# A change to a kernel

A Trainium2 kernel in raw Bass for eight cores. Each change is traced through the code before it is run; then its result is given, and at the end why.

## The kernel

This version passes the check below. Parts that the changes do not touch are left out, as marked.

~~~python
from contextlib import ExitStack
import numpy as np
import concourse.bass as bass
from concourse import mybir
F32 = mybir.dt.float32
BF16 = mybir.dt.bfloat16
ALU = mybir.AluOpType
ACT = mybir.ActivationFunctionType
AX = mybir.AxisListType
CORES = 8
B, H, W, C = 1, 56, 56, 64
N = H * W
P = 128
def on_chip(nc, ctx, signals, stage):
    def buffer(name, shape, dt=F32):
        return ctx.enter_context(nc.sbuf_tensor(f"{stage}_{name}", shape, dt))
    def semaphore(name):
        return signals.enter_context(nc.semaphore(f"{stage}_{name}"))
    return buffer, semaphore, ctx.enter_context(nc.psum_tensor(f"{stage}_banks", [P, 8, 512], F32))
# ... lines 20 to 35 left out
def nonlocal_stage(nc, signals, x, w_theta, b_theta, w_phi, b_phi, w_g, b_g, w_out, b_out, identity, ident, tokens, later):
# ... lines 37 to 74 left out
    S_BANKS, SIDE_BANKS = (0, 1, 2), (3, 4, 5)
# ... lines 76 to 82 left out
    with ExitStack() as ctx:
        sb, sem, ps = on_chip(nc, ctx, signals, "nl")
# ... lines 85 to 117 left out
        def _(pe):
# ... lines 119 to 191 left out
            def values(n):
                c, u = n // PAIRS, n % PAIRS
                pe.wait_ge(probs_ready, tile_of(c, pair(u)[-1]) + 1)
                if n == 0:
                    pe.wait_ge(act_out, emptied(AT["G", 1])[1])
                if u == 0 and c < 2:
                    free(6 + c)
                if u == 0 and c >= 2:
                    pe.wait_ge(y_ready, c - 1)
                for m in pair(u):
                    r = 64 * (m % 2)
                    mm = pe.matmul(ps[r:r + A, 6 + c % 2, 0:NQ], g[0:KT[m], m, :], probs[0:KT[m], tile_of(c, m) % 4, :], start=(m < 2), stop=(m >= NK - 2))
                mm.then_inc(pv_done, 1)
# ... lines 205 to 212 left out
            at = len(early)
            for n in range(UNITS + 1):
                jobs = list(range(at, at + len(beside[n])))
                at += len(jobs)
# ... lines 217 to 222 left out
                if n < UNITS:
                    values(n)
# ... lines 225 to 227 left out
        def _(act):
# ... lines 229 to 259 left out
            at = len(early)
            for n in range(UNITS + 1):
# ... lines 262 to 269 left out
                if n:
                    for _ in beside[n - 1]:
                        side_job(at)
                        at += 1
            for _ in beside[UNITS]:
                side_job(at)
                at += 1
        @block.vector
        def _(dve):
# ... lines 279 to 290 left out
            def side_job(n):
                what, m = JOBS[n]
                if what == "A":
                    c, kc, t = m
                    dve.wait_ge(side_mm, n + 1)
                    dve.tensor_reduce(part[:, t, kc:kc + 1], ps[0:TT, BANK[n], 0:NQ], AX.X, ALU.max).then_inc(dve_out, 1)
# ... lines 297 to 301 left out
            def maxima(c):
                STEPS = 5
                dve.tensor_reduce(nmax[:, :], part[:, :, :], AX.X, ALU.max, negate=True).then_inc(nmax_step, 1)
# ... lines 305 to 320 left out
            def tokens_out(c, n):
# ... lines 322 to 326 left out
                dve.tensor_tensor(o[:, ts, :], pt[:, :, 0:C], rec[:, ts].unsqueeze(2).broadcast_to([P, PER, C]), ALU.mult).then_inc(dve_out, 1)
# ... lines 328 to 331 left out
            at = len(early)
            for n in range(UNITS + 1):
# ... lines 334 to 337 left out
                for _ in beside[n]:
                    side_job(at)
                    at += 1
# ... lines 341 to 345 left out
def triangle_stage(nc, signals, tokens, turned_or_nodes, k):
    HEADS, DK = 8, 8
    HH = HEADS // 2
# ... lines 349 to 355 left out
    GR = 4
# ... lines 357 to 366 left out
    FI = (8, IIS - 8)
# ... lines 368 to 371 left out
    DP = DK // 2
    DH = DK // 2
    PITCH = 2 * DK
# ... lines 375 to 378 left out
    V_BANKS, S_BANKS = (0, 1, 6, 7), (2, 3, 4, 5)
# ... lines 380 to 384 left out
    GT = T2 // 2
# ... lines 386 to 390 left out
    with ExitStack() as ctx:
        sb, sem, ps = on_chip(nc, ctx, signals, "tri")
# ... lines 393 to 397 left out
        TURNED, WV = N, UI * DH * W
        area = sb("area", [P, max(2 * TURNED + WB * WV, HH * N)])
        E = area[:, 0:2 * TURNED].rearrange("p (b i l) -> p b i l", b=2, l=W)
# ... lines 401 to 407 left out
        wv_ = area[:, 2 * TURNED:2 * TURNED + WB * WV].rearrange("p (b i d l) -> p b i d l", b=WB, i=UI, d=DH)
        pool_wv = third.rearrange("p (b i d l) -> p b i d l", b=POOL_WB, i=UI, d=DH)
        v2_near = ps[:, V2_BANK, 0:DK * W].rearrange("p (d l) -> p d l", l=W)
        sums = [ps[:, SUM_BANK, 0:FI[f] * W] for f in range(2)]
# ... lines 412 to 422 left out
        X = third.rearrange("p (k n t c) -> p k n t c", k=2, n=2, c=C)[:, :, 0]
# ... lines 424 to 442 left out
        PREP_BANK = [(V_BANKS + S_BANKS)[n % 8] if n < FIRST_V else V_BANKS[(n - FIRST_V) % 4] for n in range(len(PREP))]
# ... lines 444 to 480 left out
        def _(pe):
# ... lines 482 to 550 left out
            def sums_over_j(p, f):
                if 2 * p + f:
                    pe.wait_ge(rsum_done, 2 * p + f)
                for g in range(GR):
                    mm = pe.matmul(ps[32 * g:32 * g + 32, SUM_BANK, 0:FI[f] * W], ones[:, :], shifted(E[:, p % 2, 0, :], (FIRST_II[f] * GR + g) * W, [[GR * W, FI[f]], [1, W]]), start=True, stop=True)
# ... lines 556 to 558 left out
            for p in range(HH):
# ... lines 560 to 562 left out
                for u in range(UNITS):
# ... lines 564 to 571 left out
                    for r in range(2):
                        bank, n, per = out_at(2 * ub + r)
                        for dp in range(DH // 2):
                            for g in range(GR):
                                d2 = dh * (DH // 2) + dp
                                at = DK + p % 2 * V1S + ((GR * (2 * ub + r) + g) * DP + d2) * PITCH - 2 * d2
                                mm = pe.matmul(ps[32 * g:32 * g + 2 * DK, bank, 0:2 * per * W].rearrange("p (e x) -> p e x", e=2)[:, :, n * W:(n + 1) * W],
                                               v1s_[:, at:at + 2 * DK], products[:, GR * r + g, 2 * dp:2 * dp + 2, :], start=(n == 0 and d2 == 0), stop=(n == per - 1 and d2 == DP - 1))
# ... lines 580 to 592 left out
            for n in range(4):
                if n % 2 == 0:
                    pe.wait_ge(wo_out, n + 2)
                for t in range(GT * n, GT * n + GT):
                    mm = pe.transpose(ps[0:TT, 2 + n, (t - GT * n) * C:(t - GT * n + 1) * C], yT[0:C, t * TT:(t + 1) * TT], ident[0:C, 0:C])
# ... lines 598 to 613 left out
            for h_ in range(2):
# ... lines 615 to 621 left out
                for n in (2 * h_, 2 * h_ + 1):
                    for t in range(GT * n, GT * n + GT):
                        mm = pe.matmul(ps[0:TT, 2 + n, (t - GT * n) * C:(t - GT * n + 1) * C], hid[:, t * TT:(t + 1) * TT], w2[:, :], start=True, stop=True)
                    mm.then_inc(f_mm, 1)
        def scaled_copy(engine, e, dst, src, scale):
            return engine.activation(dst, src, ACT.Copy, scale=scale) if e == "act" else engine.tensor_scalar(dst, src, scale, None, ALU.mult)
        def plain_copy(engine, e, dst, src):
            return engine.activation(dst, src, ACT.Copy) if e == "act" else engine.tensor_copy(dst, src)
        def keys_queries(engine, e, values_out=None):
# ... lines 631 to 648 left out
        def turns_out(engine, e, p, tl):
            engine.wait_ge(t_mm, p * NTL + tl + 1)
            for s in range(2):
                ins = plain_copy(engine, e, E[64 * s:64 * s + 64, p % 2, :, TL * tl:TL * tl + TL], ps[0:JP, t_bank(p, tl), :].rearrange("p (l s n) -> p s n l", l=TL, s=2)[:, s, 0:H, :])
            ins.then_inc(t_by[e], 1)
        @block.scalar
        def _(act):
# ... lines 656 to 684 left out
            def first_guess(p, f):
                act.wait_ge(sum_mm, 2 * p + f + 1)
                act.activation(guess[p][:, FC[f]], sums[f], ACT.Ln).then_inc(log_done, 1)
# ... lines 688 to 757 left out
        def weighted(engine, p, u, values):
            ub, dh = u // 2, u % 2
            for at in buffer_before(p, u):
                engine.wait_ge(used, at)
            e = E[:, p % 2, UI * ub:UI * ub + UI, :].unsqueeze(2).broadcast_to([P, UI, DH, W])
            v = values[:, DH * dh:DH * dh + DH, :].unsqueeze(1).broadcast_to([P, UI, DH, W])
            return engine.tensor_tensor(buffer_of(p, u), e, v, ALU.mult)
# ... lines 765 to 778 left out
        def _(dve):
# ... lines 780 to 798 left out
            def reciprocals(p, f):
                n = 2 * p + f + 1
                dve.wait_ge(guessed, n)
                dve.tensor_tensor(sums[f], sums[f], guess[p][:, FC[f]], ALU.mult).then_inc(newton, 1)
                dve.wait_ge(newton, n)
                dve.scalar_tensor_tensor(rsum[p][:, FC[f]], sums[f], 2.0, guess[p][:, FC[f]], ALU.subtract, ALU.mult).then_inc(rsum_done, 1)
            def heads_out(p, f):
# ... lines 806 to 808 left out
                dve.scalar_tensor_tensor(even, even, evenodd[:, 0:1], to, ALU.mult, ALU.add).then_inc(joined, 1)
                dve.wait_ge(joined, n)
                dve.wait_ge(rsum_done, n)
                dve.scalar_tensor_tensor(to, even, -1.0, by_bank(rsum[p], f), ALU.mult, ALU.mult).then_inc(half_done, 1)
# ... lines 813 to 839 left out
            def spread(src, dst, half_):
                ts = HALVES[half_]
                dve.wait_ge(ln, steps)
                step(dve.tensor_reduce(stat[:, 0, ts], src[:, ts, :], AX.X, ALU.add))
                dve.wait_ge(ln, steps)
                step(dve.tensor_scalar(stat[:, 1, ts], stat[:, 0, ts], -1.0 / C, None, ALU.mult))
                dve.wait_ge(ln, steps)
                dve.tensor_tensor(dst[:, ts, :], src[:, ts, :], stat[:, 1, ts].unsqueeze(2).broadcast_to([P, T2, C]), ALU.add).then_inc(centred, 1)
            def variance(half_, n):
                ts = HALVES[half_]
                dve.wait_ge(squared, 2 * n + half_ + 1)
                step(dve.tensor_reduce(stat[:, 0, ts], t1[:, ts, :], AX.X, ALU.add))
                dve.wait_ge(ln, steps)
                dve.tensor_scalar(stat[:, 2, ts], stat[:, 0, ts], 1.0 / C, EPS, ALU.mult, ALU.add).then_inc(var_ready, 1)
            def scaled(src, dst, gain, half_, n):
# ... lines 855 to 857 left out
                step(dve.scalar_tensor_tensor(t, v, -0.5, rstd, ALU.mult, ALU.mult))
                dve.wait_ge(ln, steps)
                step(dve.tensor_tensor(t, t, rstd, ALU.mult))
                dve.wait_ge(ln, steps)
                step(dve.scalar_tensor_tensor(rstd, t, 1.5, rstd, ALU.add, ALU.mult))
                dve.wait_ge(ln, steps)
                step(dve.tensor_tensor(src[:, ts, :], src[:, ts, :], stat[:, 3, ts].unsqueeze(2).broadcast_to([P, T2, C]), ALU.mult))
                dve.wait_ge(ln, steps)
                step(dve.tensor_tensor(src[:, ts, :], src[:, ts, :], rows[:, gain, :].unsqueeze(1).broadcast_to([P, T2, C]), ALU.mult))
                dve.wait_ge(ln, steps)
                return dve.tensor_tensor(dst, src[:, ts, :], rows[:, gain + 1, :].unsqueeze(1).broadcast_to([P, T2, C]), ALU.add)
            def added(dst, to, signal, n):
                ts = slice(GT * n, GT * n + GT)
                dve.wait_ge(signal, n + 1)
                step(dve.tensor_tensor(dst[:, ts, :], to[:, ts, :], ps[0:TT, 2 + n, 0:GT * C].rearrange("p (t c) -> p t c", c=C), ALU.add))
# ... lines 873 to 890 left out
            scaled(h2, X[:, 0], 3, 0, 1).then_inc(out_ready, 1)
            variance(1, 1)
            scaled(h2, X[:, 1], 3, 1, 1).then_inc(out_ready, 1)
def triangle_constants(nc, ctx, signals, a, nodes):
    DK, HH, GR = 8, 4, 4
    SCALE = 1.0 / float(DK) ** 0.5
    buffer = lambda name, shape: ctx.enter_context(nc.sbuf_tensor(f"tri_{name}", shape, F32))
    sem = lambda name: signals.enter_context(nc.semaphore(f"tri_{name}"))
# ... lines 899 to 905 left out
    w = lambda name: a["L1_conv_" + name]
    CLEARED = 5
    LOADS = 6 + 6 + 2 * GR + 3 + 2 * 2
    def load(queue):
        n = 0
        queue.wait_ge(cleared, CLEARED)
        plain = [(k["mask"][r:r + C, :], a["head_mask"]) for r in (0, C)]
        plain += [(k["evenodd"][:, :], a["even_odd"]), (k["w1"][0:C, :], w("W1")), (k["w2"][:, :], w("W2")), (k["b1c"][:, :], w("b1").unsqueeze(1))]
        for n in range(2):
            plain += [(k["wk"][0:C, n * C:(n + 1) * C], w("Wk")), (k["wq"][C:2 * C, n * C:(n + 1) * C], w("Wq"))]
            plain.append((k["wv"][n * C:(n + 1) * C, 0:C], w(("Wv1", "Wv2")[n])))
        for g in range(GR):
            for s in range(2):
                r = 32 * g + DK * s
                plain.append((k["wo"][r:r + DK, :, :], w("Wo")[s * HH * DK:(s + 1) * HH * DK, :].rearrange("(p d) c -> d p c", d=DK)))
        for n_, name in enumerate(("b2", "g_agg", "be_agg", "g_out", "be_out")):
            for r in ((0, P),) if n_ < 3 else ((0, W), (64, W)):
                plain.append((k["rows"][r[0]:r[0] + r[1], n_, :], w(name).unsqueeze(0).broadcast_to([r[1], C])))
        for dst, src in plain:
            queue.dma_start(dst, src).then_inc(loaded, 16)
        assert len(plain) == LOADS
        queue.wait_ge(loaded, 16 * LOADS)
    def clear(pool):
        for n, (dst, value) in enumerate(((k["mask"][:, :], 0.0), (wide[:, :, :], 0.0), (k["rows"][:, :, :], 0.0), (k["wo"][:, :, :], 0.0), (nodes, 0.0))):
            pool.memset(dst, value).then_inc(cleared, 1)
            pool.wait_ge(cleared, n + 1)
    def make(dve):
        dve.memset(k["ones"][:, :], 0.0).then_inc(made, 1)
        dve.wait_ge(made, 1)
        for s in range(2):
            dve.memset(k["ones"][64 * s:64 * s + 64, DK * s:DK * s + DK], 1.0)
        dve.memset(k["ones"][:, 2 * DK:32], 1.0)
        dve.wait_ge(loaded, 16 * LOADS)
        dve.tensor_tensor(k["smask"][:, :], k["mask"][:, 0:HH], k["mask"][:, HH:2 * HH], ALU.add).then_inc(made, 1)
        dve.wait_ge(made, 2)
        dve.tensor_scalar(k["smask"][:, :], k["smask"][:, :], SCALE, None, ALU.mult)
    return k, load, clear, make
def graph_stage(nc, signals, nodes, tokens, ident, k_):
    L = 4
    HEADS, DH = 8, 8
    EPS = 1e-5
    STREAMS = 2
    T2 = H // 2 // STREAMS
    ES = k_["edges"]
    E = [ES[l % 2] for l in range(L)]
    TJ = [512 // (2 * e) for e in ES]
    NJ = [-(-T2 // TJ[l % 2]) for l in range(L)]
    NS = [(n + 3) // 4 for n in NJ]
    CW = [TJ[l % 2] * 2 * E[l] for l in range(L)]
    CMAX = max(CW)
    GT = 7
    NG = T2 // GT
    PAIRS = T2 // 2
    NT_, NP_ = -(-PAIRS // 4), PAIRS
# ... lines 960 to 965 stand in the diff
    def cw(l, n):
        return tj(l, n) * 2 * E[l]
    TURNS = []
    for l in range(L):
        jobs = []
        for s_ in range(NS[l]):
            for t0 in range(0, TJ[l % 2], 2):
                nt = min(2, TJ[l % 2] - t0)
                nq = sum((4 * s_ + q) * TJ[l % 2] + t0 < T2 for q in range(4))
                jobs.append((s_, t0, nt, nq))
        TURNS.append(jobs)
    NTURN = [len(jobs) for jobs in TURNS]
    def before(per, l, k):
        return sum(STREAMS * per[m] for m in range(l)) + k * per[l]
    SJ = STREAMS * sum(NS)
    LK = STREAMS * L
    with ExitStack() as ctx:
        sb, sem, ps = on_chip(nc, ctx, signals, "gat")
        wqk_, wvp_, wlast, ablk, rows, half, one, gat, scat = (k_[n] for n in ("wqk", "wvp", "wlast", "ablk", "rows", "half", "one", "gather", "scatter"))
        xa = nodes.rearrange("p (k n t c) -> p k n t c", k=STREAMS, n=2, c=C)
        X, acc = xa[:, :, 0], xa[:, :, 1]
        xT = sb("xT", [P, STREAMS, PAIRS, P])
        xg = sb("xg", [P, 2, CMAX])
        az = sb("az", [P, ZB, CMAX])
        z = sb("z", [P, ZR, CMAX])
        smax = sb("smax", [P, STREAMS, 4, 2 * max(TJ)])
        se = sb("se", [P, STREAMS, 4, CMAX])
        sT = sb("sT", [P, STREAMS, T2, 2, HEADS])
        v2 = sb("v2", [P, STREAMS, T2, C])
        msg = sb("msg", [P, 2, GT, C])
        rs = sb("rs", [P, T2 * HEADS])
        y = sb("y", [P, T2, C])
        sq = sb("sq", [P, T2, C])
        yn = tokens.rearrange("p (k t) c -> p k t c", k=STREAMS)
        stat = sb("stat", [P, STREAMS, 4, T2])
        cleared = sem("cleared")
        spare_rows_zero = sem("spare_rows_zero")
        x_new = sem("x_new")
        xg_mm, xg_out, z_mm, az_done, expz_done, lnz_done, z_done, s_mm = (sem(n) for n in ("xg_mm", "xg_out", "z_mm", "az_done", "expz_done", "lnz_done", "z_done", "s_mm"))
        smax_done, s_sub, s_exp = sem("smax_done"), sem("s_sub"), sem("s_exp")
        turn_mm, proj_mm, xT_out, v2_out, acc_done = (sem(n) for n in ("turn_mm", "proj_mm", "xT_out", "v2_out", "acc_done"))
        st_mm, st_out, sig_mm, sig_done, v2g_mm, msg_done, agg_mm, agg_done = (
            sem(n) for n in ("st_mm", "st_out", "sig_mm", "sig_done", "v2g_mm", "msg_done", "agg_mm", "agg_done"))
        ln, root, sq_done, cent, var_ready, rstd_ready, normed, gained = (
            sem(n) for n in ("ln", "root", "sq_done", "cent", "var_ready", "rstd_ready", "normed", "gained"))
        block = ctx.enter_context(nc.Block())
        NCLEAR = 2
        xt_base = lambda l, k: (l * STREAMS + k) * NT_
        proj_base = lambda l, k: (l * STREAMS + k) * NP_ if l < L else LK * NP_ + k * NLAST
        @block.tensor
        def _(pe):
            def wait(signal, value):
                wait_for(pe, signal, value)
            def x_ready(l, k):
                if l:
                    wait(x_new, (l - 1) * STREAMS + k + 1)
            def turn(l, k, scored):
                wait(sig_done, l * STREAMS)
                for j in range(NT_):
                    if j:
                        wait(s_sub, scored)
                    for m in range(min(4, PAIRS - 4 * j)):
                        pair = X[:, k, 2 * (4 * j + m):2 * (4 * j + m) + 2, :].rearrange("p t c -> p (t c)")
                        mm = pe.transpose(ps[:, TURN_BANKS[j], m * P:(m + 1) * P], pair, ident[:, :])
                    mm.then_inc(turn_mm, 1)
            def turn_scores(l, k):
                turned, sbase = before(NTURN, l, k), before(NS, l, k)
                for j, (s_, t0, nt, nq) in enumerate(TURNS[l]):
                    wait(s_exp, sbase + s_ + 1)
                    if j:
                        wait(st_out, turned + j)
                    else:
                        wait(xT_out, xt_base(l, 1) + 1)
                        wait(sig_done, l * STREAMS + k)
                    for m in range(2 * nt):
                        mm = pe.transpose(ps[0:E[l], 7, m * P:(m + 1) * P], se[:, k, s_, (2 * t0 + m) * E[l]:(2 * t0 + m + 1) * E[l]], ident[:, :])
                    mm.then_inc(st_mm, 1)
            def front(l, k):
                g = l % 2
                base = before(NJ, l, k)
                sbase = before(NS, l, k)
# ... lines 1047 to 1059 stand in the diff
                            wait(agg_done, (l * STREAMS) * NG)
                        if l or k:
                            wait(v2_out, proj_base(l, k))
                        wait(acc_done, proj_base(l, k))
                    wait(xg_out, base + n + 1)
                    wait(z_done, base + max(n - ZB + 1, 0))
                    pe.matmul(ps[:, Z_BANKS[n % ZB], 0:cw(l, n)], wqk_[:, l, :], xg[:, n % 2, 0:cw(l, n)], start=True, stop=True).then_inc(z_mm, 1)
                def scores(s_):
                    last = min(4 * s_ + 4, NJ[l])
                    wait(z_done, base + last)
                    wait(s_sub, sbase + s_)
                    for n in range(4 * s_, last):
                        r = 32 * (n % 4)
# ... lines 1073 to 1079 stand in the diff
                    if n >= 7 and n % 4 == 3:
                        scores(n // 4 - 1)
                if l == 0 and k == 0:
                    wait(cleared, NCLEAR)
                    pe.matmul(ps[:, 6, :], ident[:, :], msg[:, :, :, :].rearrange("p b t c -> p (b t c)")[:, 0:512], start=True, stop=True).then_inc(spare_rows_zero, 1)
                scored = max((NJ[l] - 7) // 4 + 1, 0)
# ... lines 1086 to 1093 stand in the diff
                for s_ in range(scored, NS[l]):
                    scores(s_)
                wait(z_done, base + NJ[l])
                for j in range(NP_):
                    if j % 4 == 0:
                        wait(xT_out, xt_base(l, k) + j // 4 + 1)
                    if j >= ZB:
                        wait(v2_out, proj_base(l, k) + j - ZB + 1)
                    mm = pe.matmul(ps[:, Z_BANKS[j % ZB], 0:6 * C], xT[:, k, j, :], wvp_[:, l, :, :].rearrange("p t n -> p (t n)"), start=True, stop=True)
                    mm.then_inc(proj_mm, 1)
            def back(l, k):
                g = l % 2
                lk = l * STREAMS + k
                sbase = before(NS, l, k)
                turned = before(NTURN, l, k)
                if k:
                    turn_scores(l, k)
                wait(st_out, turned + NTURN[l])
                for u in range(2):
                    mm = pe.matmul(ps[64 * u:64 * u + 64, 7, 0:T2 * HEADS], scat[:, g, :], sT[:, k, :, u, :], start=True, stop=True)
                mm.then_inc(sig_mm, 1)
                wait(v2_out, (l + 1) * STREAMS * NP_)
                wait(xg_out, before(NJ, l, STREAMS - 1) + NJ[l])
# ... lines 1117 to 1135 stand in the diff
                for k in range(STREAMS):
                    back(l, k)
            for k in range(STREAMS):
                wait(x_new, (L - 1) * STREAMS + k + 1)
                turn(L, k, SJ)
                wait(xT_out, xt_base(L, k) + NT_)
                if k == 0:
                    wait(agg_done, LK * NG)
                wait(acc_done, proj_base(L, k))
                for j in range(NLAST):
                    for m in range(4 * j, min(4 * j + 4, PAIRS)):
                        mm = pe.matmul(ps[:, Z_BANKS[j], (m - 4 * j) * 2 * C:(m - 4 * j + 1) * 2 * C], xT[:, k, m, :], wlast[:, :, :].rearrange("p t n -> p (t n)"), start=True, stop=True)
                    mm.then_inc(proj_mm, 1)
        @block.scalar
        def _(act):
            act.wait_ge(cleared, NCLEAR)
            act.preload_act_table_set("natural_log_exp_and_others")
            def nodes_by_channels(l, k):
                for j in range(NT_):
                    act.wait_ge(turn_mm, xt_base(l, k) + j + 1)
                    act.activation(xT[:, k, 4 * j:min(4 * j + 4, PAIRS), :], ps[:, TURN_BANKS[j % len(TURN_BANKS)], 0:P * min(4, PAIRS - 4 * j)].rearrange("p (m n) -> p m n", n=P), ACT.Copy).then_inc(xT_out, 1)
            def scores_by_edge(l, k):
                g = l % 2
                lk = l * STREAMS + k
                turned = before(NTURN, l, k)
                for j, (s_, t0, nt, nq) in enumerate(TURNS[l]):
                    act.wait_ge(st_mm, turned + j + 1)
                    act.activation(shifted(sT[0:E[l], k, 0, 0, :], (4 * s_ * TJ[g] + t0) * 16, [[8, 2 * nt], [TJ[g] * 16, nq], [1, HEADS]]),
                                   ps[0:E[l], 7, 0:2 * nt * P].rearrange("p (m g h) -> p m g h", g=4, h=32)[:, :, 0:nq, 0:HEADS], ACT.Copy).then_inc(st_out, 1)
            def front(l, k):
                base = before(NJ, l, k)
                sbase = before(NS, l, k)
                def score_exp(s_):
                    act.wait_ge(s_sub, sbase + s_ + 1)
                    act.activation(se[:, k, s_, 0:CW[l]], se[:, k, s_, 0:CW[l]], ACT.Exp).then_inc(s_exp, 1)
                done = 0
                for n in range(NJ[l] + 1):
                    if n:
                        t = az[:, (n - 1) % ZB, 0:cw(l, n - 1)]
                        act.wait_ge(az_done, base + n)
                        act.activation(t, t, ACT.Exp, scale=-1.0).then_inc(expz_done, 1)
                    if n < NJ[l]:
                        act.wait_ge(z_mm, base + n + 1)
                        if n >= ZB:
                            act.wait_ge(z_done, base + n - ZB + 1)
                        act.activation(az[:, n % ZB, 0:cw(l, n)], ps[:, Z_BANKS[n % ZB], 0:cw(l, n)], ACT.Abs).then_inc(az_done, 1)
                    if n:
                        act.wait_ge(expz_done, base + n)
                        act.activation(t, t, ACT.Ln, bias=one[:, 0:1]).then_inc(lnz_done, 1)
                    if n >= 10 and n % 4 == 2:
                        score_exp(done)
                        done += 1
                nodes_by_channels(l, k)
                if k:
# ... lines 1190 to 1193 left out
                for j in range(NP_):
                    act.wait_ge(acc_done, (l * STREAMS + k) * NP_ + j + 1)
                    act.activation(v2[:, k, 2 * j:2 * j + 2, :], ps[:, Z_BANKS[j % ZB], 0:384].rearrange("p (m n) -> p m n", n=192)[:, :, 2 * C:3 * C], ACT.Copy).then_inc(v2_out, 1)
# ... lines 1197 to 1221 left out
        def _(pool):
            def row(n):
                return rows[:, n, :].unsqueeze(1).broadcast_to([P, T2, C])
            def layer_norm_end(n, k, gain):
                beside = k and n < LK - 1
                pool.wait_ge(cent, n + 1)
                if beside:
                    pool.tensor_tensor(sq[:, :, :], yn[:, k, :, :], yn[:, k, :, :], ALU.mult).then_inc(sq_done, 1)
                pool.tensor_tensor(X[:, k, :, :], yn[:, k, :, :], row(gain), ALU.mult).then_inc(gained, 1)
                if beside:
                    pool.wait_ge(var_ready, n + 1)
                    pool.tensor_tensor(stat[:, k, 3, :], stat[:, k, 2, :], half[:, :], ALU.pow).then_inc(rstd_ready, 1)
                pool.wait_ge(normed, n + 1)
                pool.tensor_tensor(X[:, k, :, :], X[:, k, :, :], row(gain + 1), ALU.add).then_inc(x_new, 1)
# ... lines 1236 to 1239 left out
        def _(dve):
# ... lines 1241 to 1247 left out
            def front(l, k):
                base = before(NJ, l, k)
                sbase = before(NS, l, k)
                def gathered(n):
                    dve.wait_ge(xg_mm, base + n + 1)
                    if n >= 2:
                        dve.wait_ge(z_mm, base + n - 1)
                    dve.tensor_copy(xg[:, n % 2, 0:cw(l, n)], ps[:, 2 + n % 2, 0:cw(l, n)]).then_inc(xg_out, 1)
                def softplus(n):
                    dve.wait_ge(lnz_done, base + n + 1)
                    dve.wait_ge(s_mm, sbase + max(n - ZR + 4, 0) // 4)
                    dve.scalar_tensor_tensor(z[:, n % ZR, 0:cw(l, n)], ps[:, Z_BANKS[n % ZB], 0:cw(l, n)], 0.0, az[:, n % ZB, 0:cw(l, n)], ALU.max, ALU.add).then_inc(z_done, 1)
                def less_maxima(s_):
                    m = CW[l] // E[l]
                    pt = ps[:, 6, 0:CW[l]].rearrange("p (m e) -> p m e", e=E[l])
                    dve.wait_ge(s_mm, sbase + s_ + 1)
                    dve.tensor_reduce(smax[:, k, s_, 0:m], pt, AX.X, ALU.max).then_inc(smax_done, 1)
                    dve.wait_ge(smax_done, sbase + s_ + 1)
                    dve.tensor_tensor(se[:, k, s_, 0:CW[l]].rearrange("p (m e) -> p m e", e=E[l]), pt,
                                      smax[:, k, s_, 0:m].unsqueeze(2).broadcast_to([P, m, E[l]]), ALU.subtract).then_inc(s_sub, 1)
                done = 0
                for n in range(NJ[l] + 2):
# ... lines 1270 to 1272 left out
                    if n < NJ[l]:
# ... lines 1274 to 1283 left out
                for j in range(NP_):
# ... lines 1285 to 1288 left out
                        dve.tensor_tensor(xa[:, k, :, ts, :], xa[:, k, :, ts, :], pt[:, :, 0:2 * C].rearrange("p t (n c) -> p n t c", n=2), ALU.add).then_inc(acc_done, 1)
                    else:
                        dve.tensor_tensor(X[:, k, ts, :], X[:, k, ts, :], pt[:, :, 0:C], ALU.add)
                        dve.tensor_copy(acc[:, k, ts, :], pt[:, :, C:2 * C]).then_inc(acc_done, 1)
            def norm_centre(k, n):
                nonlocal steps
                dve.wait_ge(ln, steps)
                dve.tensor_reduce(stat[:, k, 0, :], y[:, :, :], AX.X, ALU.add).then_inc(ln, 1)
                steps += 1
                dve.wait_ge(ln, steps)
                dve.tensor_scalar(stat[:, k, 1, :], stat[:, k, 0, :], -1.0 / C, None, ALU.mult).then_inc(ln, 1)
                steps += 1
                dve.wait_ge(ln, steps)
                dve.tensor_tensor(yn[:, k, :, :], y[:, :, :], each(k, 1), ALU.add).then_inc(cent, 1)
            def norm_spread(k, n):
                nonlocal steps
                dve.wait_ge(sq_done, n + 1)
                dve.tensor_reduce(stat[:, k, 0, :], sq[:, :, :], AX.X, ALU.add).then_inc(ln, 1)
                steps += 1
                dve.wait_ge(ln, steps)
                dve.tensor_scalar(stat[:, k, 2, :], stat[:, k, 0, :], 1.0 / C, EPS, ALU.mult, ALU.add).then_inc(var_ready, 1)
            def step(ins):
                nonlocal steps
                ins.then_inc(ln, 1)
                steps += 1
                dve.wait_ge(ln, steps)
            def newton(k):
                v, r, t = stat[:, k, 2, :], stat[:, k, 3, :], stat[:, k, 0, :]
                step(dve.scalar_tensor_tensor(t, v, -0.5, r, ALU.mult, ALU.mult))
                step(dve.tensor_tensor(t, t, r, ALU.mult))
                step(dve.scalar_tensor_tensor(r, t, 1.5, r, ALU.add, ALU.mult))
            def norm_scaled(k, n):
                dve.wait_ge(rstd_ready, n + 1)
                if k == 0 or n == LK - 1:
                    newton(k)
                dve.wait_ge(gained, n + 1)
                dve.tensor_tensor(X[:, k, :, :], X[:, k, :, :], each(k, 3), ALU.mult).then_inc(normed, 1)
            def last_norm_end(k):
                dve.wait_ge(rstd_ready, LK + k + 1)
                newton(k)
                step(dve.tensor_tensor(yn[:, k, :, :], yn[:, k, :, :], each(k, 3), ALU.mult))
                for n, op in ((2 * L + 1, ALU.mult), (2 * L + 2, ALU.add)):
                    step(dve.tensor_tensor(yn[:, k, :, :], yn[:, k, :, :], rows[:, n, :].unsqueeze(1).broadcast_to([P, T2, C]), op))
            def back(l, k):
                lk = l * STREAMS + k
                nonlocal steps
                def messages(n):
                    gr, u = n // 2, n % 2
                    dve.wait_ge(v2g_mm, lk * 2 * NG + n + 1)
                    if n == 0:
                        dve.wait_ge(st_out, before(NTURN, l, k) + NTURN[l])
                        dve.wait_ge(agg_mm, lk * 2 * NG)
                    if n >= 2:
                        dve.wait_ge(agg_mm, lk * 2 * NG + n - 1)
# ... lines 1343 to 1349 stand in the diff
                    ins = dve.tensor_tensor(y[:, GT * gr:GT * gr + GT, :].rearrange("p t (h d) -> p (t h) d", d=DH),
                                            ps[:, 4 + gr % 2, 0:GT * C].rearrange("p (n d) -> p n d", d=DH), r, ALU.mult)
                    ins.then_inc(agg_done, 1)
                dve.wait_ge(sig_mm, lk + 1)
                dve.tensor_scalar(rs[:, :], ps[:, 7, 0:T2 * HEADS], 1e-10, None, ALU.add).then_inc(ln, 1)
                steps += 1
                dve.wait_ge(ln, steps)
                dve.reciprocal(rs[:, :], rs[:, :]).then_inc(sig_done, 1)
                dve.wait_ge(sig_done, lk + 1)
                for n in range(2 * NG):
                    messages(n)
                    if n >= 3 and n % 2:
                        sums_out(n // 2 - 1)
                    if k == 1 and n == 1:
                        norm_spread(0, l * STREAMS)
                    if k == 1 and n == 3:
                        norm_scaled(0, l * STREAMS)
                sums_out(NG - 1)
                dve.wait_ge(agg_done, lk * NG + NG)
                dve.wait_ge(acc_done, (l * STREAMS + k + 1) * NP_)
                dve.tensor_tensor(y[:, :, :], y[:, :, :], X[:, k, :, :], ALU.add).then_inc(ln, 1)
                steps += 1
                norm_centre(k, l * STREAMS + k)
            for l in range(L):
                for k in range(STREAMS):
                    front(l, k)
                for k in range(STREAMS):
                    back(l, k)
            norm_spread(1, LK - 1)
            norm_scaled(1, LK - 1)
            for k in range(STREAMS):
                for j in range(NLAST):
                    ts = slice(8 * j, min(8 * j + 8, T2))
                    m = ts.stop - ts.start
                    dve.wait_ge(proj_mm, proj_base(L, k) + j + 1)
                    dve.tensor_tensor(acc[:, k, ts, :], acc[:, k, ts, :], ps[:, Z_BANKS[j], 0:m * C].rearrange("p (t c) -> p t c", c=C), ALU.add).then_inc(acc_done, 1)
                dve.wait_ge(acc_done, proj_base(L, k) + NLAST)
                dve.wait_ge(cent, LK + k)
                dve.tensor_tensor(y[:, :, :], acc[:, k, :, :], rows[:, 2 * L, :].unsqueeze(1).broadcast_to([P, T2, C]), ALU.add).then_inc(ln, 1)
                steps += 1
                if k:
                    norm_spread(0, LK)
                norm_centre(k, LK + k)
            last_norm_end(0)
            norm_spread(1, LK + 1)
            last_norm_end(1)
def graph_constants(nc, ctx, signals, a):
    L, BETA, J = 4, 0.8, W + 7
    T2 = H // 4
    edges = (a["L2_conv_edge_skel"], a["L2_conv_edge_cay"])
    ES = [e.shape[1] for e in edges]
    buffer = lambda name, shape, dt=F32: ctx.enter_context(nc.sbuf_tensor(f"gat_{name}", shape, dt))
    sem = lambda name: signals.enter_context(nc.semaphore(f"gat_{name}"))
    k = {"edges": ES, "wqk": buffer("wqk", [P, L, P]), "wvp": buffer("wvp", [P, L, 2, 3 * C]), "wlast": buffer("wlast", [P, 2, C]), "ablk": buffer("ablk", [P, L, 32]), "rows": buffer("rows", [P, 2 * L + 3, C]),
         "half": buffer("half", [P, T2]), "one": buffer("one", [P, 1]), "gather": [[buffer(f"gather{g}{d}", [P, 2 * ES[g]]) for d in range(2)] for g in range(2)],
# ... lines 1405 to 1407 left out
    def later(ctx):
# ... lines 1409 to 1428 left out
        def clear(pool):
            flat = [(k["wvp"][:, :, :, :], 0.0), (k["wlast"][:, :, :], 0.0), (ecol_i[:, :], 0), (k["half"][:, :], -0.5), (k["one"][:, :], 1.0), (k["scatter"][:, :, :], 0.0)]
            flat += [(k["gather"][g][d][:, :], 0.0) for g in range(2) for d in range(2)]
# ... lines 1432 to 1434 left out
        def make(dve):
# ... lines 1436 to 1443 left out
            for g in range(2):
                for d in range(2):
                    e = erow[:, g, d, 0:ES[g]]
                    step(dve.tensor_scalar(neg[:, 0:ES[g]], ends[g][d][:, :], 0.0, float(J), ALU.is_lt, ALU.mult))
                    step(dve.tensor_tensor(e, neg[:, 0:ES[g]], ends[g][d][:, :], ALU.add))
                    for u in range(2):
                        dve.tensor_scalar(k["gather"][g][d][64 * u:64 * u + 64, u * ES[g]:(u + 1) * ES[g]], e[64 * u:64 * u + 64, :], rowj[64 * u:64 * u + 64, 0:1], None, ALU.is_equal)
            step(dve.tensor_scalar(neg[:, 0:2], ecol_i[:, :], 0.0, float(J), ALU.is_lt, ALU.mult))
# ... lines 1452 to 1454 left out
            for l in range(L):
                dve.tensor_scalar(k["ablk"][:, l, :], hmask[:, :], acol[:, l:l + 1], None, ALU.mult)
            dve.tensor_scalar(k["wvp"][:, :, :, 0:C], k["wvp"][:, :, :, 0:C], 1.0 - BETA, None, ALU.mult)
            dve.tensor_scalar(k["wvp"][:, :, :, 2 * C:3 * C], k["wvp"][:, :, :, 2 * C:3 * C], BETA, None, ALU.mult)
# ... lines 1459 to 1462 left out
def fourier_constants(nc, ctx, signals, a):
    D = 2 * C
    buffer = lambda name, shape: ctx.enter_context(nc.sbuf_tensor(f"fft_{name}", shape, F32))
    sem = lambda name: signals.enter_context(nc.semaphore(f"fft_{name}"))
# ... lines 1467 to 1469 left out
    def later(tokens):
# ... lines 1471 to 1477 left out
        def make(dve):
            dve.wait_ge(loaded, 16 * LOADS)
            for w in k["w"]:
                dve.tensor_scalar(w[C:D, 0:C], w[C:D, 0:C], -1.0, None, ALU.mult)
        return load, clear, make
    return k, later
def fourier_stage(nc, signals, x, ident, k, out):
# ... lines 1485 to 1490 left out
    BANKS = 8
    GT = 7
    LAST = H // 2 // GT
# ... lines 1494 to 1505 left out
    with ExitStack() as ctx:
        sb, sem, ps = on_chip(nc, ctx, signals, "fft")
# ... lines 1508 to 1521 left out
        def _(sp):
            image = out[0].rearrange("(t u) w c -> u w t c", u=2)
            for j in range(LAST):
                sp.wait_ge(out_by["dve"], copied("dve", FIRST["back_w"] + j + 1))
                for u in range(2):
                    ts = slice(GT * j, GT * j + GT)
# ... lines 1528 to 1530 left out
        def _(pe):
# ... lines 1532 to 1541 left out
            for j in range(4):
                at = bank("along_w", j)
                for m in range(16):
                    for u in range(2):
                        rows = slice(ROW * u, ROW * u + W)
                        for lo, part in ((LO, "w_real"), (HI, "w_imag")):
                            mm = pe.matmul(at[lo + T * u:lo + T * u + T, m * KW:(m + 1) * KW], x[rows, :, 16 * j + m], tabs(part, rows), start=True, stop=True)
                mm.then_inc(mm_done, 1)
            done("along_w")
            for j in range(2):
                at = bank("along_h", j)
                for m in range(KWS[j]):
                    for lo, part in ((LO, "h_real"), (HI, "h_imag")):
                        mm = pe.matmul(at[lo:lo + C, m * KH:(m + 1) * KH], Z[:, :, KWS[0] * j + m], tabs(part), start=True, stop=True)
# ... lines 1556 to 1562 left out
            for j in range(4):
                at = bank("turn", j)
                for kw in range(8 * j, min(8 * j + 8, KW)):
                    for lo in (LO, HI):
                        mm = pe.matmul(at[lo:lo + KH, (kw - 8 * j) * C:(kw - 8 * j + 1) * C], S2[lo:lo + C, kw, :], ident[lo:lo + C, lo:lo + C], start=True, stop=True)
# ... lines 1568 to 1570 left out
            for j in range(8):
                at = bank("back_h", j)
                for m in range(8):
                    for lo, part in ((LO, "back_h_real"), (HI, "back_h_imag")):
                        mm = pe.matmul(at[lo:lo + KW, m * H:(m + 1) * H], turned[:, :, 8 * j + m], tabs(part), start=True, stop=True)
                mm.then_inc(mm_done, 1)
            done("back_h")
            for j in range(LAST):
                at = bank("back_w", j)
                for u in range(2):
                    t = H // 2 * u + GT * j
                    mm = pe.matmul(at[ROW * u:ROW * u + ROW, 0:C * GT], tabs("back_w"), V[:, :, t:t + GT], start=True, stop=True)
                mm.then_inc(mm_done, 1)
        def copies(engine, e, copy):
            for name, j in [(name, j) for name, count in STAGE for j in range(count)]:
# ... lines 1586 to 1589 left out
                at = ps[:, job % BANKS, :]
                lo = LO if e == "act" else HI
                cols = slice(HALF[0] * j, HALF[0] * j + HALF[j % 2])
                if name == "along_w":
                    copy(Z[lo:lo + 2 * T, 16 * j:16 * j + 16, :], at[lo:lo + 2 * T, 0:16 * KW].rearrange("p (c n) -> p c n", n=KW))
                if name == "along_h":
                    copy(S[:, KWS[0] * j:KWS[0] * j + KWS[j], :], at[:, 0:KWS[j] * KH].rearrange("p (a b) -> p a b", b=KH))
                if name == "turn":
# ... lines 1598 to 1600 left out
                    copy(turned[lo:lo + KH, 8 * j:8 * j + m, :], at[lo:lo + KH, 0:m * C].rearrange("p (a b) -> p a b", b=C))
                if name == "back_h":
                    copy(V[lo:lo + KW, 8 * j:8 * j + 8, :], at[lo:lo + KW, 0:8 * H].rearrange("p (a b) -> p a b", b=H))
                if name == "dense1":
                    engine.activation(S1[:, cols], at[:, 0:HALF[j]], ACT.Relu, bias=bd[0][:, 0:1]).then_inc(out_by[e], 1)
                if name == "dense2":
                    v = S2[:, :, :].rearrange("p a b -> p (a b)")[:, cols]
                    c = clip[:, j, 0:HALF[j]]
                    engine.tensor_scalar(v, at[:, 0:HALF[j]], bd[1][:, 0:1], None, ALU.add).then_inc(out_by[e], 1)
# ... lines 1610 to 1613 left out
                if name == "back_w":
                    ts = slice(GT * j, GT * j + GT)
                    engine.tensor_tensor(Y[:, ts, :].rearrange("p t c -> p c t"), at[:, 0:C * GT].rearrange("p (c t) -> p c t", t=GT),
# ... lines 1617 to 1628 left out
def dft_tables():
# ... lines 1630 to 1641 left out
    both = np.where((kw == 0) | (kw == W // 2), 1.0, 2.0)[:, None]
    upper = {"w_real": c1, "w_imag": -s1, "h_real": by_32(c2), "h_imag": by_32(-s2), "back_h_real": c2.T, "back_h_imag": s2.T, "back_w": both * c1.T}
    lower = {"w_real": c1, "w_imag": -s1, "h_real": by_32(s2), "h_imag": by_32(c2), "back_h_real": -s2.T, "back_h_imag": c2.T, "back_w": -both * s1.T}
    table = np.zeros((P, sum(n for _, n in DFT_PARTS)), np.float32)
    at = 0
    for name, n in DFT_PARTS:
        for first, parts in ((0, upper), (64, lower)):
            m = parts[name]
            table[first:first + m.shape[0], at:at + m.shape[1]] = m
        at += n
    return table
def conv_sequence(nc, a, out):
    with ExitStack() as signals, ExitStack() as ctx:
# ... lines 1655 to 1659 left out
        gat, gat_later = graph_constants(nc, ctx, signals, a)
# ... lines 1661 to 1673 left out
        graph_stage(nc, signals, nodes[:, :], rows, ident, gat)
        fourier_stage(nc, signals, tokens, ident, fft, out)
def laid_out(inputs):
# ... lines 1677 to 1679 left out
    for l in range(4):
        w = a.pop(f"L2_conv_wqkv{l + 1}").reshape(8, 48, C)
        q, k, v1, v2 = (w[:, s].reshape(-1, C) for s in (slice(0, 16), slice(16, 32), slice(32, 40), slice(40, 48)))
        wqk.append(np.concatenate([q.T, k.T], 0))
        wvp.append(np.concatenate([v1.T, proj[:, C * l:C * (l + 1)].T, v2.T], 1))
# ... lines 1685 to 1717 left out
~~~

## The check

Each version is built for the chip and then run in the instruction-level simulator with its race detector on. The run must end, and the outputs must be finite and agree with the reference within bounds. A version can fail by a data race, a semaphore race, a deadlock, NaN or inf, wrong values, a read of memory that it has not written, or a refusal by the build. The simulator fills memory that was never written with NaN and refuses most reads of bytes that still belong to an earlier tile.

## Change 1, to the kernel above

~~~diff
--- before.py
+++ after.py
@@ -960,6 +960,7 @@
     NLAST = -(-T2 // 8)
     Z_BANKS = (4, 5, 0, 1)
     TURN_BANKS = (7, 6)
+    V_BANKS = (2, 3, 0, 1)
     ZB, ZR = len(Z_BANKS), 8
     def tj(l, n):
         return min(TJ[l % 2], T2 - n * TJ[l % 2])
@@ -1047,13 +1048,21 @@
                 x_ready(l, k)
                 def gather(n, k=k):
                     base = before(NJ, l, k)
-                    if n < 2 and k == 0:
+                    if n == 0 and k == 0:
                         wait(msg_done, l * STREAMS * 2 * NG)
-                    wait(xg_out, base + max(n - 1, 0))
-                    for m in range(tj(l, n)):
-                        for d in range(2):
-                            mm = pe.matmul(ps[64 * d:64 * d + C, 2 + n % 2, m * 2 * E[l]:(m + 1) * 2 * E[l]], X[:, k, n * TJ[g] + m, :], gat[g][d][:, :], start=True, stop=True)
-                    mm.then_inc(xg_mm, 1)
+                    wait(xg_out, base + n)
+                    both = [c for c in (n, n + 1) if c < NJ[l]]
+                    for m in range(TJ[g]):
+                        for half in range(2):
+                            for c in both:
+                                if m < tj(l, c):
+                                    u = (half + c - n) % 2
+                                    at = (2 * m + u) * E[l]
+                                    for d in range(2):
+                                        mm = pe.matmul(ps[64 * d:64 * d + C, 2 + c % 2, at:at + E[l]], X[64 * u:64 * u + 64, k, c * TJ[g] + m, :],
+                                                       gat[g][d][64 * u:64 * u + 64, u * E[l]:(u + 1) * E[l]], start=True, stop=True)
+                                    if m == tj(l, c) - 1 and half == 1:
+                                        mm.then_inc(xg_mm, 1)
                 def queries_keys(n):
                     if n == 0:
                         if k == 0:
@@ -1073,7 +1082,7 @@
                         mm = pe.matmul(ps[r:r + 32, 6, 0:cw(l, n)], ablk[:, l, :], z[:, n % ZR, 0:cw(l, n)], start=True, stop=True)
                     mm.then_inc(s_mm, 1)
                 for n in range(NJ[l] + 1):
-                    if n < NJ[l] and (k == 0 or n >= 2):
+                    if n < NJ[l] and n % 2 == 0 and (k == 0 or n >= 2):
                         gather(n)
                     if n:
                         queries_keys(n - 1)
@@ -1086,8 +1095,7 @@
                 turn(l, k, sbase + scored)
                 if k == 0:
                     x_ready(l, 1)
-                    for n in range(2):
-                        gather(n, 1)
+                    gather(0, 1)
                 else:
                     turn_scores(l, 0)
                 wait(xT_out, xt_base(l, k) + NT_)
@@ -1117,19 +1125,18 @@
                 wait(z_done, before(NJ, l, STREAMS - 1) + NJ[l])
                 def values(n):
                     gr, u = n // 2, n % 2
-                    wait(msg_done, lk * 2 * NG + max(n - 1, 0)) if n >= 2 else wait(msg_done, lk * 2 * NG)
-                    pe.matmul(ps[0:E[l], 2 + n % 2, 0:GT * C], gat[g][1][:, u * E[l]:(u + 1) * E[l]], v2[:, k, GT * gr:GT * gr + GT, :], start=True, stop=True).then_inc(v2g_mm, 1)
+                    wait(msg_done, lk * 2 * NG)
+                    pe.matmul(ps[0:E[l], V_BANKS[n], 0:GT * C], gat[g][1][64 * u:64 * u + 64, u * E[l]:(u + 1) * E[l]], v2[64 * u:64 * u + 64, k, GT * gr:GT * gr + GT, :], start=True, stop=True).then_inc(v2g_mm, 1)
                 def sums(n):
                     gr, u = n // 2, n % 2
                     wait(msg_done, lk * 2 * NG + n + 1)
                     if u == 0:
                         wait(agg_done, lk * NG + max(gr - 1, 0))
                     pe.matmul(ps[64 * u:64 * u + 64, 4 + gr % 2, 0:GT * C], scat[:, g, :], msg[:, n % 2, :, :], start=True, stop=True).then_inc(agg_mm, 1)
-                for n in range(2 * NG + 1):
-                    if n < 2 * NG:
-                        values(n)
-                    if n:
-                        sums(n - 1)
+                for n in range(2 * NG):
+                    values(n)
+                for n in range(2 * NG):
+                    sums(n)
             for l in range(L):
                 for k in range(STREAMS):
                     front(l, k)
@@ -1343,7 +1350,7 @@
                     ts = slice(GT * gr, GT * gr + GT)
                     s_ = sT[0:E[l], k, ts, u, :].unsqueeze(3).broadcast_to([E[l], GT, HEADS, DH])
                     dve.tensor_tensor(msg[0:E[l], n % 2, :, :].rearrange("p t (h d) -> p t h d", d=DH),
-                                      ps[0:E[l], 2 + n % 2, 0:GT * C].rearrange("p (t h d) -> p t h d", h=HEADS, d=DH), s_, ALU.mult).then_inc(msg_done, 1)
+                                      ps[0:E[l], V_BANKS[n], 0:GT * C].rearrange("p (t h d) -> p t h d", h=HEADS, d=DH), s_, ALU.mult).then_inc(msg_done, 1)
                 def sums_out(gr):
                     dve.wait_ge(agg_mm, lk * 2 * NG + 2 * gr + 2)
                     r = rs[:, GT * HEADS * gr:GT * HEADS * (gr + 1)].unsqueeze(2).broadcast_to([P, GT * HEADS, DH])
~~~

### Trace

1. The hunks, in order.
 - Adds `V_BANKS = (2, 3, 0, 1)`, PSUM banks for the values matmuls.
 - `gather(n)` now handles chunks n and n+1. It waits for `xg_out` at `base + n`, splits each matmul into K=64 halves `u` of `E[l]` columns, writes banks `2 + c % 2`, and increments `xg_mm` inside the nest. The `msg_done` wait stays only for n == 0, k == 0.
 - The front loop calls `gather` only for even n.
 - `gather(0, 1)` replaces two calls.
 - `values` uses `V_BANKS[n]`, K=64 operands and a fixed `msg_done` wait. All values are issued before all sums.
 - The DVE `messages` reads `V_BANKS[n]`.

2. Numbers. `H` = 56 and `STREAMS` = 2 give T2 = 14. GT = 7 gives NG = 2, so n in `values` runs 0..3 and matches the four entries of `V_BANKS`. `TJ = 512 // (2 * e)`. The edge count is an input shape, not printed. `ps[0:E[l], ...]` bounds E by 128, so TJ is at least 2 and NJ at most 7.

3. Do the halves give the same values? The old matmul contracted 128 rows with `gat[g][d]`. That buffer is cleared and then written only at `[64u:64u+64, u*ES:(u+1)*ES]`. The other half of each column block is zero, so K=64 over the matching rows is the same sum. Columns `(2*m+u)*E` tile the old range exactly. Each matmul has `start=True, stop=True` on disjoint columns, so clearing has_written bits cannot hurt finished data. `v2[64u:64u+64]` pairs with the same rows of `gat[g][1]`. Shapes are lhsT [64, 64] with rhs [64, E], and lhsT [64, E] with rhs [64, 448]; both are legal, starting at partitions 0 and 64.

4. Could the paired gather deadlock? On PE, n=0 issues chunks 0 and 1; n=1 issues `queries_keys(0)`; n=2 needs `xg_out` at base+2. `gathered(0)` and `gathered(1)` need only `xg_mm`. At n=4, base+4 is needed; `gathered(3)` waits `z_mm` at base+2, given by `queries_keys(1)` issued at n=2. At n=6, `gathered(5)` wants `z_mm` base+4, from `queries_keys(3)` at PE trip 4. Each is issued earlier. Some DVE loop lines (1270-1272, 1274-1283) are left out, so its exact interleaving is not visible, but the visible waits form no cycle.

5. Are banks 2 and 3 free at each gather? `xg_out >= base + n` means every earlier chunk was copied out. For k=1, base is NJ further, so all stream 0 chunks are out. After a layer, the n == 0 wait on `msg_done` covers banks 2, 3, 0 and 1, and chunk 1 follows it in program order.

6. Are the increments in the order that the reader assumes? `gathered(n)` does `dve.wait_ge(xg_mm, base + n + 1)` and copies bank `2 + n % 2`. PE increments under `if m == tj(l, c) - 1 and half == 1`. With equal sizes, at the last m chunk n increments first, then n+1, which is correct. Where the partner is shorter, its last m comes sooner.
 - TJ = 2: NJ = 7, sizes 2 each, pairs equal, chunk 6 alone. Sound.
 - TJ = 3: NJ = 5, sizes 3,3,3,3,2; chunk 4 is alone. Sound.
 - TJ = 4 (E from 52 to 64): NJ = 4, sizes 4,4,4,2. In gather(2), chunk 3 finishes at m=1 and gives the increment to base+3. Chunk 2 still has m=2 and m=3 to write into bank 2. `gathered(2)` passes and reads bank 2 while TensorE writes it.
 - TJ = 5 or 6: NJ = 3, chunk 2 alone. TJ = 7: 7,7, sound. TJ = 8 to 13: unequal pair, same fault.
 
 No other wait closes it: the `z_mm` wait in `gathered(2)` asks only for base+1. The old code incremented after each whole chunk. The fault is therefore real for any edge list of 52 to 64 edges, and some smaller ones.

7. Is such an E likely? The node count in the constants is J = W + 7 = 63, so a tree of 62 edges or one edge per node would give TJ = 4. The existing code has `for t0 in range(0, TJ[l % 2], 2)` and `nt = min(2, ...)`, needless were TJ always 2. The `n >= 7` and `n >= 10` branches suit TJ = 2. The shape itself stays unseen.

8. Row tiles on PE. Consecutive matmuls now use rows 0:64 and 64:128. In a pair the order is bank 2 from rows 0, bank 3 from rows 64, then bank 2 from rows 64, which queues behind the bank 3 matmul on its own tile. The PSUM page of the Trainium skill states that different row tiles must not write one bank and quadrant at once, and that software must keep them apart. For a chunk alone (chunk 6 of 7, chunk 4 of 5) or past the shorter partner's end, the sequence is tile (0,0), (0,64), (64,0), (64,64), all into one bank. Tile (0,0) and tile (64,0) share quadrants 0 and 1 with nothing between. That is a bank conflict by the chip's rule. Whether the check models concurrency inside one engine is not stated.

9. `values`: banks 2, 3, 0, 1 with rows 0, 64, 0, 64, so neighbours differ in bank. Banks 0 and 1 last held projections. ACT's `v2_out` follows `acc_done`, and `back` waits for `v2_out` at `(l + 1) * STREAMS * NP_` and for all `z_done`. For k=1, `msg_done >= lk * 4` frees all four. The next layer writes bank 0 only after gather(0)'s `msg_done` wait; last-layer projections use banks 4 and 5.

10. Values before sums: `messages(2)` needs `agg_mm` at lk*4+1, from `sums(0)`, which needs only `msg_done` lk*4+1. `sums(2)` waits `agg_done` at lk*NG. No cycle, and `msg[n % 2]` stays guarded.

11. Weighing. The back-part rewrite holds: `v2_out`, `msg_done` and `agg_mm` close it. The weak place is `gather`. With an unequal pair the increments come reversed and DVE reads bank 2 during PE writes; lone chunks put two row tiles into one bank. Both would show as a race. Should both graphs have 65 or more edges, and the check treat PE writes as ordered, the version would pass. The race is forecast by a modest margin.

Verdict before the run: it fails with a data race (chance of passing: 45 in 100).

### Result

The version failed with a data race.

~~~text
PsumBankConflict: PSUM bank conflict (core 0): PE WRITE(gat_banks) and the earlier PE WRITE(gat_banks) both use PSUM bank 2, partitions 0-31, and nothing orders them: the earlier instruction is PE instruction #2509 and engine PE is only synchronized with PE instructions through #2508. PSUM collision: two Tensor Engine matmuls from different row tiles (stationary operands at SBUF partitions 0 and 64, tiling mode 64x64) write the same PSUM bank quadrant (partitions 0-63 and 0-63) without ordering. The PE array runs different row tiles of one tiling mode concurrently; on trn2 this is NRT error 1004 (PSUM_COLLISION) at 4 or more fp32 columns per matmul and silently wrong sums at 1-2 columns.
Prior Instruction I-5731 :  PE Matmult out=[dt.float32@gat_banks_set+1024:[[4096, 64], [1, 49]]] in=[dt.float32@gat_gather00_set:[[98, 64], [1, 49]], dt.float32@nodes_set:[[3584, 64], [1, 64]]] start_tensor_calc=True stop_tensor_calc=True tile_size=(64, 64) tile_position=(0, 0) 
Current Instruction I-5735 :  PE Matmult out=[dt.float32@gat_banks_set+1073:[[4096, 64], [1, 49]]] in=[dt.float32@gat_gather00_set+6321:[[98, 64], [1, 49]], dt.float32@nodes_set+229376:[[3584, 64], [1, 64]]] start_tensor_calc=True stop_tensor_calc=True tile_size=(64, 64) tile_position=(64, 0) 
~~~

## Trying a fix

Step 8 saw this hazard for lone chunks but cleared pairs; the message shows a pair. Both writes have m = 0 and d = 0 of chunk 0: I-5731 is u = 0 at bank 2, column 0, tile (0, 0); I-5735 is u = 1 at column 49 (1073 - 1024), tile (64, 0). The four-number gap fits two matmuls for chunk 0, then two for chunk 1. Queueing behind bank 3 on rows 64 does not order bank 2 against rows 0. The line writing `2 + c % 2` set it off. A repair must give each row tile its own bank. Bank `2 + u` does so, and both chunks fit, since 2 * TJ * E is at most 512. DVE then reads both banks, so it must wait for the whole pair, which also cures step 6's reversed increments.

~~~diff
--- before.py
+++ after.py
@@ -1058,7 +1058,7 @@
                                 if m < tj(l, c):
                                     u = (half + c - n) % 2
-                                    at = (2 * m + u) * E[l]
+                                    at = ((c - n) * TJ[g] + m) * E[l]
                                     for d in range(2):
-                                        mm = pe.matmul(ps[64 * d:64 * d + C, 2 + c % 2, at:at + E[l]], X[64 * u:64 * u + 64, k, c * TJ[g] + m, :],
+                                        mm = pe.matmul(ps[64 * d:64 * d + C, 2 + u, at:at + E[l]], X[64 * u:64 * u + 64, k, c * TJ[g] + m, :],
                                                        gat[g][d][64 * u:64 * u + 64, u * E[l]:(u + 1) * E[l]], start=True, stop=True)
                                     if m == tj(l, c) - 1 and half == 1:
@@ -1257,8 +1257,10 @@
                 sbase = before(NS, l, k)
                 def gathered(n):
-                    dve.wait_ge(xg_mm, base + n + 1)
+                    dve.wait_ge(xg_mm, base + min(n - n % 2 + 2, NJ[l]))
+                    at = n % 2 * TJ[l % 2] * E[l]
                     if n >= 2:
                         dve.wait_ge(z_mm, base + n - 1)
-                    dve.tensor_copy(xg[:, n % 2, 0:cw(l, n)], ps[:, 2 + n % 2, 0:cw(l, n)]).then_inc(xg_out, 1)
+                    dve.tensor_copy(xg[:, n % 2, 0:cw(l, n)].rearrange("p (m u e) -> p u m e", u=2, e=E[l]),
+                                    ps[:, 2:4, at:at + tj(l, n) * E[l]].rearrange("p u (m e) -> p u m e", e=E[l])).then_inc(xg_out, 1)
                 def softplus(n):
                     dve.wait_ge(lnz_done, base + n + 1)
~~~

Rows 0 now write only bank 2 and rows 64 only bank 3 in every gather, and the next pair waits for both copies. The DVE wait counts each chunk's last matmul, so no pair is read while being written; the copy restores the old column order in `xg`. New risks are the two-bank, four-dimensional copy and the left-out DVE loop, though one `gather` call issues both increments without a wait between. `values` already keeps row tiles in separate banks. A pass is likely. Chance of passing: 82 in 100.

The patched version passed the check.

The pass bears out the row-tile cause and shows that the two-bank copy builds and gives right values; the patched version was not run on a chip. The patch cures the fault: within the gathers each row tile keeps its own bank. It gives up an overlap: DVE can no longer copy the first chunk of a pair while PE still writes the second. The bank change and the pair wait were not tested apart. The try says that a repair "must give each row tile its own bank", which is stricter than the rule: an ordering between the two writes, or separate quadrants, would also meet it (not run).

## Why change 1 failed

The rule comes from the PSUM page of the Trainium skill: two matmuls from different row tiles of one tiling mode must not write one bank and quadrant unordered. Disjoint columns do not help, since the unit is the bank and quadrant. Before the change, one 128-row matmul filled both halves, so the gather had no second row tile. A chip is exposed to it: for such a collision the page gives error 1004 at 4 or more columns, and here there are 49. Whether these two matmuls overlap in time on a chip was not run.

The trace in hindsight. The forecast was right. Step 11 rested it on two faults, and the one reported is the row-tile rule of step 8. That step wrongly spared the pairs, in "which queues behind the bank 3 matmul on its own tile". By the same rule lone chunk 2 would break too (not run).

Step 7 is false in "The `n >= 7` and `n >= 10` branches suit TJ = 2": TJ = 2 gives NJ = 7, which lets n reach only 7 in the ACT loop, so the `n >= 10` branch never runs. Its guess of 62 edges is settled as 49 for graph 0.

Step 6's reversed increments follow from the code for TJ = 4 and for TJ = 8 to 13 but are absent at TJ = 5; graph 1's count stays unprinted. The patched version makes DVE wait for both increments of a pair, so their order no longer matters. Step 8's doubt on modelling within one engine is settled: the check does model it. Step 10 is false in saying that `sums(0)` needs only `msg_done`: it also waits for `agg_done` at lk*NG, which the DVE gives in the previous `back`, so the step's finding of no cycle stands. Step 4 rested partly on left-out DVE lines.

To carry over. When a 128-row matmul is split into 64-row halves, check that every pair of matmuls from different row tiles of one tiling mode writes different banks or quadrants, or is ordered. A matmul of the same tiling mode placed between them on another bank orders nothing.
